# A change to a kernel

A Trainium2 kernel in raw Bass. Each change is traced through the code before it is run; then its result is given, and at the end why.

## The inputs

From the reference program:

~~~python
kernel_name = 'mk_hybrid_d1_jaxref_r8_c4e386'
~~~

The reference program's inputs, by name, type and shape:

~~~text
L0_attn_a_x: float32 [8, 512, 128]
L0_attn_a_W: float32 [400, 128]
L0_attn_b_Wq: float32 [128, 128]
L0_attn_b_Wk: float32 [128, 128]
L0_attn_b_Wv: float32 [128, 128]
L0_attn_b_Wgamma: float32 [128, 16]
L0_attn_b_Wf: float32 [128, 16]
L0_attn_b_Wg1: float32 [128, 8]
L0_attn_b_Wg2: float32 [8, 128]
L0_attn_b_Wo: float32 [128, 128]
L0_attn_b_norm_w: float32 [128]
L0_ffn_w_red: float32 [128, 16]
L0_ffn_wg: float32 [8, 16]
L0_ffn_w1: float32 [8, 128, 512]
L0_ffn_b1: float32 [8, 512]
L0_ffn_w2: float32 [8, 512, 128]
L0_ffn_b2: float32 [8, 128]
~~~

## The kernel

This version passes the check below. Parts that the changes do not touch are left out, as marked.

~~~python
from contextlib import ExitStack
import concourse.bass as bass
from concourse import mybir
F32 = mybir.dt.float32
BF16 = mybir.dt.bfloat16
I32 = mybir.dt.int32
ALU = mybir.AluOpType
ACT = mybir.ActivationFunctionType
AX = mybir.AxisListType
RMAX = bass.bass_isa.ReduceOp.max
P = 128
B, T, C = 8, 512, 128
H, HD = 16, 8
# ... lines 14 to 43 left out
CH = 8
NCH = T // CH
EPS_K = 1e-12
def attention(nc, x, xin, W, fs, keep, w_red, wg, b1, b2):
    with ExitStack() as ctx:
        def sb(name, shape, dt=F32):
            return ctx.enter_context(nc.sbuf_tensor("a_" + name, shape, dt))
# ... lines 51 to 56 left out
        wn = sb("wn", [P, 4, C])
# ... lines 58 to 134 left out
        TURN, QK, VALUES, SUMS, DECAY = 4, 6, 9, 15, 22
# ... lines 136 to 141 left out
        def _(sp):
# ... lines 143 to 145 left out
            def features(bb, k):
                for c, done in enumerate(("split_hi", "split_mid", "split_lo")):
                    sp.wait_ge(s[done], 2 * bb + 2)
                    for t, at in enumerate((Q_AT, K_AT)):
                        sp.dma_start(scratch[k, t, :, at[c], :],
                                     parts[:, t, c, :].unsqueeze(1).broadcast_to([P, len(range(NPARTS)[at[c]]), T]))\
# ... lines 152 to 187 left out
        def _(pool):
            st = 0
            def step(ins):
                nonlocal st
                st += 1
                ins.then_inc(s["c_step"], 1)
                pool.wait_ge(s["c_step"], st)
# ... lines 195 to 198 left out
            pool.wait_ge(s["c_step"], st)
# ... lines 200 to 206 left out
            pool.wait_ge(s["c_step"], st)
# ... lines 208 to 213 left out
            pool.wait_ge(s["c_step"], st)
# ... lines 215 to 225 left out
            pool.wait_ge(s["c_step"], st)
            pool.sem_inc(s["consts"], 1)
            def values_off(bb, k, j, first=False):
# ... lines 229 to 236 left out
                pool.tensor_tensor(
                    vo[:, vo_at(j, j + 1):vo_at(j, j + 1) + n, :, :],
                    vd[:, k, j, :, :].unsqueeze(1).broadcast_to([P, n, NP, 18]),
                    reach[:, :, j, j:NM - 1].rearrange("p a i -> p i a").unsqueeze(3)
                    .broadcast_to([P, n, NP, 18]), ALU.mult).then_inc(s["vo_done"], 1)
# ... lines 242 to 263 left out
            def add_half(b, k, hf):
                step = 5 * (2 * b + hf)
                pool.wait_ge(s["fin_step"], step + 3)
                pool.tensor_tensor(y[:, :, :, :], acc[:, :, :, 0:HD],
                                   rnorm[:, :, :].unsqueeze(3).broadcast_to([P, 16, 2, HD]), ALU.mult)\
# ... lines 269 to 354 left out
        def _(act):
            act.dma_start(wn[:, 0:3, :], W[0:3 * C, :].rearrange("(j p) c -> p j c", p=P)).then_inc(s["w_in"], 16)
            act.dma_start(wn[0:H, 3, :], W[3 * C:3 * C + H, :]).then_inc(s["w_in"], 16)
            act.wait_ge(s["w_in"], 32)
            act.activation(sq[:, :], wn[:, 0, :], ACT.Square, accum_out=wss[:, 0:1]).then_inc(s["guard_step"], 1)
            act.activation(dia_sb[:, 0, 0:C], wn[:, 1, :], ACT.Square, accum_out=wss[:, 1:2]).then_inc(s["guard_step"], 1)
# ... lines 361 to 364 left out
            def turned(bb):
                act.wait_ge(s["xnT_ps"], bb + 1)
                act.wait_ge(s["v_ps"], bb)
                act.activation(xnT[:, :], M0[:, :], ACT.Copy).then_inc(s["xnT_sb"], 1)
            def split_high(bb, t):
                act.wait_ge(s["qk_ps"], 2 * bb + t + 1)
                act.wait_ge(s["parts_out"], 96 * bb)
                act.activation(parts[:, t, 0, :], (M0, M1)[t][:, :], ACT.Copy).then_inc(s["split_hi"], 1)
            def split_mid(bb, t):
                act.wait_ge(s["split_rest"], 2 * bb + t + 1)
                act.activation(parts[:, t, 1, :], rest[:, t, :], ACT.Copy).then_inc(s["split_mid"], 1)
            def values(bb, k, q, first=False):
# ... lines 377 to 382 left out
                for par in range(2):
                    lo, hi = L * par, L * par + L
                    act.activation(
                        vd[lo:hi, k, 4 * q:4 * q + 4, :, 9 * par:9 * par + HD],
                        (M0, M1)[q][lo:hi, 0:288].rearrange("p (m c) -> p m c", c=72)[:, :, 0:64]
                        .rearrange("p m (a d) -> p m a d", d=HD), ACT.Copy).then_inc(s["v_sb"], 1)
# ... lines 389 to 417 left out
            def off_copy(b, hf):
# ... lines 419 to 421 left out
                act.activation(off_sb[:, hf, :], pOff[:, :], ACT.Copy).then_inc(s["off_done"], 1)
# ... lines 423 to 462 left out
            act.activation(here[:, 1:NM, :], here[:, 0:1, :].broadcast_to([KC, NM - 1, P]), ACT.Copy)\
                .then_inc(s["consts"], 1)
            act.activation(there[:, :, 1:NM, :], there[:, :, 0:1, :].broadcast_to([KC, NP, NM - 1, L]), ACT.Copy)\
# ... lines 466 to 483 left out
        def _(dve):
# ... lines 485 to 535 left out
            dve.tensor_scalar(wn[:, 0, :], wn[:, 0, :], guard[:, 1:2], None, ALU.mult).then_inc(s["w_scaled"], 1)
            def normalize(bb, first=False):
# ... lines 538 to 540 left out
                for i in range(TT):
                    j = TT * bb + i
                    dve.tensor_scalar(xn[:, i, :], x[:, bass.ds(j, 1), :].rearrange("p a c -> p (a c)"),
                                       mv[:, bass.ds(j, 1), 0:1].rearrange("p a c -> p (a c)"),
                                       rstd[:, 0, bass.ds(j, 1)], ALU.subtract, ALU.mult).then_inc(s["xn_done"], 1)
# ... lines 546 to 588 left out
            def reach_sums(bb):
# ... lines 590 to 594 left out
                dve.tensor_tensor(reach[:, :, :, :], b_cum[:, :, :].unsqueeze(2).broadcast_to([P, NP, NM, NM]),
                                  tail[:, :, :].unsqueeze(3).broadcast_to([P, NP, NM, NM]), ALU.add)\
# ... lines 597 to 617 left out
            def finish(b, k, hf, part):
# ... lines 619 to 627 left out
                if part == 0:
                    et = e_tok[:, k, :].rearrange("p (a x) -> p a x", x=4)[:, :, 2 * hf:2 * hf + 2].unsqueeze(3)\
                        .broadcast_to([P, 16, 2, 9])
# ... lines 631 to 635 left out
                if part == 3:
                    dve.tensor_tensor(y[:, :, :, :], acc[:, :, :, 0:HD],
                                      rnorm[:, :, :].unsqueeze(3).broadcast_to([P, 16, 2, HD]), ALU.mult)\
                        .then_inc(s["fin_step"], 1)
                if part == 4:
                    xs = x[:, bass.ds(TT * b, TT), :].rearrange("p i (a c) -> p (i a) c", c=32)[:, :, 16 * hf:16 * hf + 16]
# ... lines 642 to 716 left out
        def _(pe):
# ... lines 718 to 724 left out
            for j in range(3):
                pe.transpose(M0[:, P * j:P * j + P], wn[:, j, :], ident[:, :])
            pe.transpose(M0[:, 384:400], wn[0:H, 3, :], ident[0:H, 0:H]).then_inc(s["guard_step"], 1)
# ... lines 728 to 766 left out
            def decay_sums(bb, m):
# ... lines 768 to 780 left out
                pe.matmul(M[:, :].rearrange("p (a t) -> p a t", t=L), ident_b[:, :],
                          never[:, :].unsqueeze(1).broadcast_to([P, NP, L]), start=False, stop=True)\
                    .then_inc(s["decay_ps"], 1)
            def scores(b, k, n):
# ... lines 785 to 790 left out
                for Q in range(4):
                    p = 2 * Q + hf
                    at = L * (end - first) * (Q % 2)
                    for par in range(2):
                        lo, hi = L * par, L * par + L
                        ins = pe.matmul(pS[lo:hi, 2 * (n % 2) + Q // 2, at:at + L * (end - first)],
# ... lines 797 to 799 left out
            def attend(b, k, n):
# ... lines 801 to 813 left out
                for i in range(first, end):
                    for Q in range(4):
                        p = 2 * Q + hf
                        lo, hi = 32 * Q, 32 * Q + 18
                        wi = w[:, Q, L * (i - first):L * (i - first) + L]
# ... lines 819 to 889 left out
def experts(nc, x, xs_dram, ys_dram, s, keep, f, w_red, wg, w1, b1, w2, b2, out):
    with ExitStack() as ctx:
        def sb(name, shape, dt=F32):
            return ctx.enter_context(nc.sbuf_tensor(f"f{f}_" + name, shape, dt))
# ... lines 894 to 908 left out
        before = keep["before"]
# ... lines 910 to 970 left out
        def _(sp):
# ... lines 972 to 978 left out
            def ffn(f):
                sp.wait_ge(s["til_step"], 9 * f + 1)
                for e in range(E):
                    end = sp.value_load(fill[0:1, e:e + 1], min_val=0, max_val=(E - 1) * AREA + B * T)
                    sp.dma_start(xs_dram[f][bass.ds(end, ST), :].rearrange("(p a) c -> p (a c)", p=P),
# ... lines 984 to 987 left out
                def load(r, q):
                    j = SLOTS * r + q
                    g = NS * f + j
                    row = sp.value_load(rows[0:1, bass.ds(j, 1)], min_val=0, max_val=SPARE_ROW)
# ... lines 992 to 997 left out
                    sp.dma_start(xs[:, q, :, :], xs_dram[f][bass.ds(row, ST), :]
# ... lines 999 to 1001 left out
                    sp.dma_start(w1s[:, q, :], w1[bass.ds(e, 1), :, :].rearrange("e p f -> p (e f)"))\
# ... lines 1003 to 1005 left out
                    sp.dma_start(w2s[:, q, :, :], w2[bass.ds(e, 1), :, :].rearrange("e (k p) d -> p (e k) d", p=P))\
                        .then_inc(ws_in[q], 16)
                    sp.dma_start(bias[:, q, :], biasT[:, bass.ds(e, 1), :].rearrange("p e k -> p (e k)")).then_inc(ws_in[q], 16)
# ... lines 1009 to 1029 left out
        def _(pool):
            def ffn(f):
# ... lines 1032 to 1034 left out
                for i in range(NT):
# ... lines 1036 to 1038 left out
                    pool.indirect_dma_start(xs_dram[f][:, :], bass.IndirectOffsetOnAxis(ap=pos[:, i:i + 1], axis=0),
                                            xa[:, i, :], None).then_inc(s["scat_done"], 16)
                def give_back(r, q):
                    pool.wait_ge(s["o_sb"], NS * f + SLOTS * r + q + 1)
                    pool.sem_inc(s["give"], 1)
                    for a in range(NC2):
                        pool.indirect_dma_start(ys_dram[f][:, :], bass.IndirectOffsetOnAxis(ap=who[:, q, a:a + 1], axis=0),
# ... lines 1046 to 1053 left out
        def _(act):
# ... lines 1055 to 1057 left out
            def ffn(f):
                act.wait_ge(s["f_consts"], 1)
                act.activation(grid(oh, 0)[:, :, 0], area_at[:, :], ACT.Copy).then_inc(s["carry"], 1)
# ... lines 1061 to 1064 left out
                def turned(g):
# ... lines 1066 to 1069 left out
                    act.activation(rT[:, g % 2, :], (bA, bB)[g % 2][:, :], ACT.Copy).then_inc(s["rT_sb"], 1)
                def carry(g):
# ... lines 1072 to 1075 left out
                    act.activation(grid(oh, g + 1)[:, :, 0], grid(cinc, g)[:, :, tiles_of(g)], ACT.Copy).then_inc(s["carry"], 1)
# ... lines 1077 to 1087 left out
                def x_copy(r, q, late=True):
# ... lines 1089 to 1092 left out
                    act.activation(xsT[:, q % 2, :], bA[:, 0:ST], ACT.Copy).then_inc(s["x_sb"], 1)
# ... lines 1094 to 1116 left out
        def _(dve):
# ... lines 1118 to 1166 left out
            def choose(g):
# ... lines 1168 to 1170 left out
                tb = top[:, at].unsqueeze(2).broadcast_to([P, n, E])
# ... lines 1172 to 1177 left out
                dve.tensor_tensor(hit[:, at, :], hit[:, at, :], pref[:, :].unsqueeze(1).broadcast_to([P, n, E]),
# ... lines 1179 to 1184 left out
                dve.tensor_tensor(grid(oh, g)[:, :, 1:], pref[:, :].unsqueeze(2).broadcast_to([P, E, n]),
                                  first[:, at].unsqueeze(1).broadcast_to([P, E, n]), ALU.is_equal)\
# ... lines 1187 to 1205 left out
            def tiles():
# ... lines 1207 to 1216 left out
                step(dve.tensor_tensor(more[:, :, :], total.unsqueeze(2).broadcast_to([P, E, nk]), k_at[:, :, :],
# ... lines 1218 to 1221 left out
                step(dve.tensor_tensor(past[:, :, :], tile_at[:, :].unsqueeze(2).broadcast_to([P, NS, E]),
                                       ends[:, :].unsqueeze(1).broadcast_to([P, NS, E]), ALU.is_ge))
                step(dve.tensor_tensor(past_r[:, :, :], past[:, :, :],
                                       rest_e[:, :].unsqueeze(1).broadcast_to([P, NS, E]), ALU.mult))
# ... lines 1226 to 1401 left out
def delta_rule(nc, x, row_in, counted, Wq, Wk, Wv, Wgamma, Wf, Wg1, Wg2, Wo, norm_w):
    with ExitStack() as ctx:
        def sb(name, shape, dt=F32):
            return ctx.enter_context(nc.sbuf_tensor("d_" + name, shape, dt))
# ... lines 1406 to 1413 left out
        for n in """cc_step c_consts stat_done rstd_step rstd_ready cw_in cn_done
            p_ps p_sb kp_done kd_ps gp_ps fg_in v_in knorm_sq knorm_step
            fg_sig decay_step prod_done sums_done qk_red w_step kpp_sb chain fetched act_step po_mul sum_ps o_red o_last
            gate_sig wo_step ot_ps oy_ps ost_step o_rstd o_sqrt ost_done""".split():
            s[n] = sem("d_" + n)
        (k_in, k_in_0), (q_in, q_in_0), (cs_ps, cs_ps_0) = counted
        og_done = [sem(f"og_done{k}") for k in range(2)]
        cq_out, cf_out = ([sem(f"{n}{k}") for k in range(2)] for n in ("cq_out", "cf_out"))
        o_out = [(cq_out[k], 8 * B) for k in range(2)] + [(cf_out[k], 16 * B) for k in range(2)]
        ident = sb("ident", [P, P])
        ones = sb("ones", [P, P])
        stats = sb("stats", [P, NT, 6])
        mv = sb("mv", [P, NT, 2])
        rstd = sb("rstd", [P, 4, NT])
        wqkv = sb("wqkv", [P, 3, C])
        wfg = sb("wfg", [P, 2 * H + HD])
        wg2 = sb("wg2", [2 * H + HD, C])
        wo = sb("wo", [P, C])
        nw = sb("nw", [P, 1])
        wo_c = sb("wo_c", [P, C])
        og = sb("og", [P, 3, T])
        eps_ln = sb("eps_ln", [P, 1])
        gate = sb("gate", [P, B, T])
        Q = sb("Q", [P, HD, CH, NCH])
        K = sb("K", [P, HD, CH, NCH])
        W = sb("W", [P, HD, CH, NCH])
        V = sb("V", [P, HD, CH, NCH])
        fg = sb("fg", [P, 2, T])
        alpha = sb("alpha", [P, T])
        beta = sb("beta", [P, T])
        G = sb("G", [P, CH, CH + 1, NCH])
        LL = sb("LL", [P, CH, CH, NCH])
        QQ = sb("QQ", [P, CH, CH, NCH])
        pb_d = sb("pb_d", [P, CH * HD * NCH])
        pb_p = sb("pb_p", [P, CH * HD * NCH])
        cn = pb_d[:, 0:2 * T].rearrange("p (k i c) -> p k i c", k=2, c=C)
        act3 = (og, pb_d[:, 2 * T:5 * T].rearrange("p (i t) -> p i t", t=T))
        cT = (pb_p[:, 0:T], pb_p[:, T:2 * T])
        fgl = (pb_p[0:2 * H, 2 * T:3 * T], pb_p[0:2 * H, 3 * T:4 * T])
        O = LL[:, :, :, :].rearrange("p j i c -> p (j i c)").rearrange("p (d t) -> p d t", t=T)
        og_flat = og[:, :, :].rearrange("p i t -> p (i t)")
        n_pu = HD * CH * (HD + 1)
        pu = og_flat[:, 0:2 * n_pu].rearrange("p (a v j k) -> p a v j k", a=2, v=HD, j=CH)
        ahead = og_flat[:, 2 * n_pu:2 * n_pu + 4 * CH * HD].rearrange("p (a i x) -> p a i x", a=2, i=2)
        g_flat = G[:, :, :, :].rearrange("p j i c -> p (j i c)")
        ob_a = g_flat[:, n_pu:n_pu + B * T // 2].rearrange("p (b t) -> p b t", b=B)
        ob_b = g_flat[:, n_pu + B * T // 2:n_pu + 3 * B * T // 4].rearrange("p (b t) -> p b t", b=B)
# ... lines 1461 to 1466 stand in the diff
        omv = sb("omv", [P, NT, 2])
        ors = sb("ors", [P, 2, NT])
        c0 = psum("c0", [P, T])
        c1 = psum("c1", [P, T])
        c2 = psum("c2", [P, T])
        c3 = psum("c3", [P, T])
        c4 = psum("c4", [P, T])
        c5 = psum("c5", [P, T])
        c6 = psum("c6", [P, T])
        c7 = psum("c7", [P, T])
        S = [t[:, 0:HD * HD].rearrange("p (v k) -> p v k", k=HD) for t in (c0, c1)]
        X = [t[:, 0:HD * CH].rearrange("p (v j) -> p v j", j=CH) for t in (c2, c3)]
        block = ctx.enter_context(nc.Block())
        def item(kind, b):
            at = 5 * b + 1 + ("q", "T", "k", "v", "f").index(kind)
            if kind == "T":
                return at - 5 if b else 0
            return at - 1 if b == B - 1 and kind != "q" else at
        def bank(kind, b):
            return (c0, c1, c2)[item(kind, b) % 3]
        N_ITEMS = item("f", B - 1) + 1
        pick = LL[:, :, :, :].rearrange("p j i c -> p (j i c)")[:, 0:2 * P - H]
        kd_in = [G[:, :, :, :].rearrange("p j i c -> p (j i c)")[:, 2304 * k:2304 * k + 2304] for k in range(2)]
        kd_sum = ((c3[:, :], 0), (c4[:, :], 512), (c6[:, :], 1024), (c7[:, 0:256], 1536), (c5[:, :], 1792))
        rn_of = W[:, :, :, :].rearrange("p d j c -> p (d j c)")
        N_KK = 5
        QK = [(j, lo, min(4, j + 1 - lo)) for j in range(CH) for lo in range(0, j + 1, 4)]
        banks = (c0, c1, c2, c3, c4, c5, c6, c7)
        def slot(k):
            return (c0, c1, c2, c5, c6, c7)[k // 2][:, 256 * (k % 2):256 * (k % 2) + 256]
        def qk_total(k, n):
            return slot(k)[:, 0:NCH * n].rearrange("p (i c) -> p i c", c=NCH)
        KW = [(i, lo, min(4, CH - lo)) for i in range(CH - 1) for lo in range(i, CH, 4)]
        PIECES = [("qk",) + p for p in QK] + [("kw",) + p for p in KW]
        KW_AT = len(QK)
        def held(g, n):
            return (pb_d, pb_p)[g // 2 % 2][:, 2048 * (g % 2):2048 * (g % 2) + 512 * n]
        def kw_total(i):
            return banks[3 + i % 2]
        UNITS = [(0, 0), (1, 0), (0, 1), (1, 1), (2, 0), (2, 1), (3, 0), (3, 1)]
# ... lines 1507 to 1515 left out
        def _(sp):
# ... lines 1517 to 1530 left out
            def relayout():
                for b in range(B):
# ... lines 1533 to 1540 left out
                    if b == 5:
                        to_heads(0, Q, 0, 4, q_in)
# ... lines 1543 to 1549 left out
                to_heads(0, Q, 4, 8, q_in)
                to_heads(2, V, 0, 4, s["v_in"])
                to_heads(2, V, 4, 8, s["v_in"])
            def back():
                o_rows = o_dram.rearrange("b (h d) t -> (b h) d t", d=HD)
                for k, (lo, hi, groups) in enumerate(((0, T // 2, 8), (T // 2, 3 * T // 4, 12), (3 * T // 4, T, 16))):
                    sp.wait_ge(s["o_red"], groups)
                    if k == 2:
                        sp.wait_ge(s["o_last"], 2)
                    sp.dma_start(o_rows[:, :, lo:hi], O[:, :, lo:hi]).then_inc(o_out[k][0], 16)
                    sp.wait_ge(o_out[k][0], o_out[k][1] + 16)
                    if k == 0:
                        for q in range(4):
                            sp.dma_start(ob_a[:, 2 * q:2 * q + 2, :],
                                         o_dram[2 * q:2 * q + 2, :, lo:hi].rearrange("b p t -> p b t"))\
                                .then_inc(row_in[q], 16)
                    else:
                        for h in range(2):
                            sp.dma_start((ob_b, ob_c)[k - 1][:, 4 * h:4 * h + 4, :],
                                         o_dram[4 * h:4 * h + 4, :, lo:hi].rearrange("b p t -> p b t"))\
                                .then_inc(row_in[2 * k + 2 + h], 16)
            relayout()
            back()
        @block.gpsimd
        def _(pool):
            st = 0
            def step(ins):
                nonlocal st
                st += 1
                ins.then_inc(s["cc_step"], 1)
                pool.wait_ge(s["cc_step"], st)
            step(pool.memset(ident[:, :], 0.0))
            step(pool.memset(ones[:, :], 1.0 / C))
            step(pool.memset(eps_ln[:, :], EPS_LN))
            step(pool.memset(pick[:, :], 0.0))
            step(pool.memset(pick[:, P - H:P], 1.0))
            step(pool.affine_select(out=pick[:, P - H:P], in_=pick[:, P - H:P], compare_op=ALU.is_ge, fill=0.0,
                                    base=0, pattern=[[-HD, H]], channel_multiplier=1))
            step(pool.affine_select(out=pick[:, P - H:P], in_=pick[:, P - H:P], compare_op=ALU.is_ge, fill=0.0,
                                    base=HD - 1, pattern=[[HD, H]], channel_multiplier=-1))
            step(pool.memset(QQ[:, :, :, :].rearrange("p j i c -> p (j i c)"), 0.0))
            pool.affine_select(out=ident[:, :], in_=ident[:, :], compare_op=ALU.not_equal, fill=1.0,
                               base=0, pattern=[[-1, P]], channel_multiplier=1).then_inc(s["c_consts"], 1)
# ... lines 1593 to 1604 stand in the diff
                pool.tensor_tensor(po[:, 8:16],
                                   QQ[:, :, :, bass.ds(c, 1)].rearrange("p j i c -> p i (j c)").unsqueeze(3)
# ... lines 1607 to 1612 stand in the diff
                for a in range(8):
                    outputs(r, a)
            for a in range(8):
# ... lines 1616 to 1622 stand in the diff
                        .then_inc(og_done[0], 1)
        @block.scalar
        def _(act):
            act.wait_ge(s["rstd_step"], 1)
            act.activation(rstd[:, 2, :], rstd[:, 1, :], ACT.Sqrt).then_inc(s["rstd_step"], 1)
            def turned(b):
                act.wait_ge(s["p_ps"], item("T", b) + 1)
                act.activation(cT[b % 2].rearrange("p (j c) -> p j c", j=CH),
                               bank("T", b)[:, :].rearrange("p (c j) -> p j c", j=CH), ACT.Copy).then_inc(s["p_sb"], 1)
            def silu(i, b):
                kind = "qkv"[i]
                act.wait_ge(s["p_ps"], item(kind, b) + 1)
                act.activation(act3[b % 2][:, i, :], bank(kind, b)[:, :], ACT.Silu).then_inc(s["p_sb"], 1)
            turned(0)
            for b in range(B):
                if b >= 2:
                    act.wait_ge(cf_out[b % 2], 32 * (b // 2))
                    act.wait_ge(cq_out[b % 2], 16 * (b // 2))
                    act.wait_ge(s["kp_done"], b - 1)
                silu(0, b)
                if b + 1 < B:
                    turned(b + 1)
                silu(1, b)
                silu(2, b)
                act.wait_ge(s["p_ps"], item("f", b) + 1)
                act.activation(gate[2 * H:2 * H + HD, b, :].rearrange("p (c j) -> p c j", j=CH),
                               bank("f", b)[2 * H:2 * H + HD, :].rearrange("p (j c) -> p c j", j=CH), ACT.Copy)
                act.activation(fgl[b % 2], bank("f", b)[0:2 * H, :], ACT.Copy).then_inc(s["p_sb"], 1)
            act.wait_ge(s["kd_ps"], B)
            act.activation(rn_of[:, T:2 * T], c5[:, :], ACT.Sqrt).then_inc(s["knorm_sq"], 1)
# ... lines 1653 to 1658 stand in the diff
                    .then_inc(s["kpp_sb"], 1)
            act.wait_ge(s["kpp_sb"], CH - 1)
            def keep_out(r, a, chunks=4):
                g = 2 * r + a
                act.wait_ge(s["sum_ps"], g + 1)
                act.activation(O[:, :, bass.ds(4 * CH * g, CH * chunks)],
                               (c5, c6)[a][:, 0:64 * chunks].rearrange("p (t v) -> p v t", v=HD), ACT.Copy)\
                    .then_inc(s["o_red"], 1)
            def fetch(c, at):
                act.activation(g_ahead[:, at:at + 1], G[:, CH - 1, 0, bass.ds(c, 1)], ACT.Copy)
                act.activation(ahead[:, at, 0].rearrange("p (k j) -> p k j", k=HD),
                               K[:, :, :, bass.ds(c, 1)].rearrange("p k j c -> p k (j c)"), ACT.Copy)
                act.activation(pu[:, at, :, :, HD], V[:, :, :, bass.ds(c, 1)].rearrange("p v j c -> p v (j c)"), ACT.Copy)
                act.activation(ahead[:, at, 1].rearrange("p (j k) -> p j k", j=CH),
                               W[:, :, :, bass.ds(c, 1)].rearrange("p d j c -> p j (d c)"), ACT.Copy)\
                    .then_inc(s["fetched"], 1)
            def serve(r, a, last=False):
                c = 8 * r + a
                early = isinstance(r, int) and 8 * r + a < 2
                act.wait_ge(s["chain"], 4 * c + 2)
                act.activation(ps[:, :, :, CH], S[a % 2], ACT.Copy, scale=g_ahead[:, a % 2:a % 2 + 1])\
                    .then_inc(s["act_step"], 1)
                if not early:
                    act.wait_ge(s["po_mul"], 2 * c - 3)
                act.activation(s_sb[:, a % 2].rearrange("p k v -> p v k"), S[a % 2], ACT.Copy)\
                    .then_inc(s["act_step"], 1)
                if not (last and a == 7):
                    act.wait_ge(s["act_step"], 3 * c + 1)
                    fetch(c + 1, (a + 1) % 2)
                act.wait_ge(s["chain"], 4 * c + 4)
                if not early:
                    act.wait_ge(s["po_mul"], 2 * c - 2)
                act.activation(x_sb[:, a % 2].rearrange("p j v -> p v j"), X[a % 2], ACT.Copy)\
                    .then_inc(s["act_step"], 1)
            def gate_of(b):
                act.wait_ge(s["gp_ps"], b + 1)
                act.activation(gate[:, b, :], (c4, c7)[b % 2][:, :], ACT.Sigmoid).then_inc(s["gate_sig"], 1)
            def round_of(r, first=False, last=False):
                for a in range(8):
# ... lines 1698 to 1715 left out
        def _(dve):
# ... lines 1717 to 1741 left out
            def key_products(b):
                k = act3[b % 2][:, 1, :].rearrange("p (j c) -> p j c", j=CH)
                to = kd_in[b % 2]
                def square(lo, j, i, n):
                    dve.tensor_tensor(to[:, lo:lo + NCH * n * n].rearrange("p (j i c) -> p j i c", j=n, i=n),
                                      k[:, j:j + n, :].unsqueeze(2).broadcast_to([P, n, n, NCH]),
                                      k[:, i:i + n, :].unsqueeze(1).broadcast_to([P, n, n, NCH]), ALU.mult)
# ... lines 1749 to 1767 left out
            def product(g):
# ... lines 1769 to 1771 left out
                if kind == "kw":
                    dve.tensor_tensor(held(g, n).rearrange("p (i d c) -> p i d c", d=HD, c=NCH),
                                      LL[:, j, lo:lo + n, :].unsqueeze(2).broadcast_to([P, n, HD, NCH]),
                                      K[:, :, lo:lo + n, :].rearrange("p d i c -> p i d c"), ALU.mult)\
                        .then_inc(s["prod_done"], 1)
                else:
                    dve.tensor_tensor(held(g, n).rearrange("p (d i c) -> p d i c", d=HD, c=NCH),
                                      K[:, :, lo:lo + n, :], Q[:, :, j:j + 1, :].broadcast_to([P, HD, n, NCH]), ALU.mult)\
                        .then_inc(s["prod_done"], 1)
            dn = 0
            def dstep(ins):
                nonlocal dn
                dn += 1
                ins.then_inc(s["decay_step"], 1)
                dve.wait_ge(s["decay_step"], dn)
            f, gm, rn = fg[:, 0, :], fg[:, 1, :], rn_of[:, T:2 * T]
            fj = f.rearrange("p (j c) -> p j c", j=CH)
            aj = alpha[:, :].rearrange("p (j c) -> p j c", j=CH)
# ... lines 1790 to 1797 left out
            dstep(dve.scalar_tensor_tensor(alpha[:, :], f, -1.0, f, ALU.mult, ALU.mult))
            dstep(dve.tensor_tensor(alpha[:, :], alpha[:, :], gm, ALU.mult))
            dstep(dve.tensor_copy(G[:, 0, 0, :], fj[:, 0, :]))
            dve.wait_ge(s["knorm_step"], 2)
            dstep(dve.tensor_copy(G[:, :, :, :].rearrange("p j i c -> p (j i) c")[:, 1:CH * CH + CH:CH + 2, :],
                                  rn.rearrange("p (j c) -> p j c", j=CH)))
            dstep(dve.tensor_tensor(alpha[:, :], alpha[:, :], rn, ALU.mult))
            for j in range(1, CH):
                dstep(dve.tensor_tensor(G[:, j, 0:j + 1, :], G[:, j - 1, 0:j + 1, :],
                                        fj[:, j:j + 1, :].broadcast_to([P, j + 1, NCH]), ALU.mult))
            dstep(dve.tensor_copy(bj[:, 0, :], aj[:, 0, :]))
            dstep(dve.tensor_tensor(bj[:, 1:CH, :], aj[:, 1:CH, :], G[:, 0:CH - 1, 0, :], ALU.mult))
            for j in range(1, CH):
                dve.tensor_tensor(LL[:, j, 0:j, :], G[:, j - 1, 1:j + 1, :], aj[:, j:j + 1, :].broadcast_to([P, j, NCH]),
                                  ALU.mult).then_inc(s["decay_step"], 1)
# ... lines 1813 to 1815 left out
            dve.wait_ge(s["decay_step"], dn)
            def key_sums(at, j, i, n):
                dve.tensor_tensor(LL[:, j:j + n[0], i:i + n[1], :],
                                  at.rearrange("p (j i c) -> p j i c", j=n[0], i=n[1]),
                                  LL[:, j:j + n[0], i:i + n[1], :], ALU.mult).then_inc(s["qk_red"], 1)
            key_sums(c3[:, :], 4, 0, (2, 4))
            key_sums(c4[:, :], 6, 0, (2, 4))
            key_sums(c6[:, 0:256], 2, 0, (2, 2))
            key_sums(c6[:, 256:512], 6, 4, (2, 2))
            pairs = LL[:, :, :, :].rearrange("p j i c -> p (j i) c")[:, CH:CH * CH:2 * CH + 2, :]
            dve.tensor_tensor(pairs, c7[:, 0:256].rearrange("p (j c) -> p j c", c=NCH), pairs, ALU.mult)\
                .then_inc(s["qk_red"], 1)
            dve.wait_ge(s["p_ps"], N_ITEMS)
            dve.wait_ge(k_in, k_in_0 + 48)
            dve.wait_ge(q_in, q_in_0 + 32)
            for g in range(4):
                product(g)
            dve.wait_ge(s["knorm_step"], 2)
            dve.tensor_tensor(W[:, :, :, :].rearrange("p d j c -> p d (j c)"), K[:, :, :, :].rearrange("p d j c -> p d (j c)"),
                              beta[:, :].unsqueeze(1).broadcast_to([P, HD, T]), ALU.mult).then_inc(s["w_step"], 1)
            wn = 1
            dve.wait_ge(s["qk_red"], N_KK)
            dve.wait_ge(s["w_step"], wn)
            for i in range(1, CH - 1):
                m = CH - 1 - i
                t = og[:, 0:2, :].rearrange("p a t -> p (a t)")[:, 0:NCH * m * i]\
                    .rearrange("p (j l c) -> p j l c", l=i, c=NCH)
                dve.wait_ge(s["w_step"], wn)
                dve.tensor_tensor(t, LL[:, i + 1:CH, i:i + 1, :].broadcast_to([P, m, i, NCH]),
                                  LL[:, i:i + 1, 0:i, :].broadcast_to([P, m, i, NCH]), ALU.mult).then_inc(s["w_step"], 1)
                dve.wait_ge(s["w_step"], wn + 1)
                dve.tensor_tensor(LL[:, i + 1:CH, 0:i, :], LL[:, i + 1:CH, 0:i, :], t, ALU.add).then_inc(s["w_step"], 1)
                wn += 2
                product(3 + i)
            product(10)
            product(11)
            dve.wait_ge(s["w_step"], wn)
            for i in range(CH - 1):
                dve.tensor_tensor(LL[:, i, i + 1:CH, :], LL[:, i + 1:CH, i, :], G[:, CH - 1, i + 2:CH + 1, :], ALU.mult)\
                    .then_inc(s["w_step"], 1)
            dve.tensor_copy(LL[:, :, :, :].rearrange("p j i c -> p (j i) c")[:, 0:CH * CH:CH + 1, :],
                            G[:, CH - 1, 1:CH + 1, :]).then_inc(s["w_step"], 1)
            wn += CH
# ... lines 1859 to 1869 stand in the diff
                dve.wait_ge(s["sums_done"], (k | 1) + 1)
                dve.tensor_tensor(QQ[:, j, lo:lo + n, :], qk_total(k, n), G[:, j, lo + 1:lo + n + 1, :], ALU.mult)\
                    .then_inc(s["qk_red"], 1)
            dve.wait_ge(s["qk_red"], N_KK + len(QK))
            for i in range(1, CH):
                m = CH - i
                t = og[:, 0:2, :].rearrange("p a t -> p (a t)")[:, 0:NCH * m * i]\
                    .rearrange("p (j l c) -> p j l c", l=i, c=NCH)
                if KW_AT + 4 + i < len(PIECES):
                    product(KW_AT + 4 + i)
                dve.wait_ge(s["w_step"], wn)
                dve.tensor_tensor(t, QQ[:, i:CH, i:i + 1, :].broadcast_to([P, m, i, NCH]),
                                  LL[:, i:i + 1, 0:i, :].broadcast_to([P, m, i, NCH]), ALU.mult).then_inc(s["w_step"], 1)
                dve.wait_ge(s["w_step"], wn + 1)
                dve.tensor_tensor(QQ[:, i:CH, 0:i, :], QQ[:, i:CH, 0:i, :], t, ALU.add).then_inc(s["w_step"], 1)
                wn += 2
            dve.wait_ge(s["prod_done"], len(PIECES))
            dve.tensor_tensor(K[:, :, CH - 1, :], K[:, :, CH - 1, :],
                              G[:, CH - 1, CH:CH + 1, :].broadcast_to([P, HD, NCH]), ALU.mult).then_inc(s["w_step"], 1)
            wn += 1
            dve.wait_ge(s["w_step"], wn)
            dve.wait_ge(s["v_in"], 32)
            dve.wait_ge(s["kpp_sb"], CH - 1)
            def chain(r, a):
                c = 4 * r + a
                n = 4 * c
                at = a % 2
                k_c = ahead[:, at, 0].rearrange("p (k j) -> p k j", k=HD)
                w_c = ahead[:, at, 1].rearrange("p (j k) -> p j k", j=CH)
                dve.wait_ge(s["fetched"], c + 1)
                dve.wait_ge(s["chain"], n + 1)
                dve.tensor_tensor(pu[:, at, :, :, 0:HD], w_c.unsqueeze(1).broadcast_to([P, HD, CH, HD]),
                                  S[at].unsqueeze(2).broadcast_to([P, HD, CH, HD]), ALU.mult)\
                    .then_inc(s["chain"], 1)
                if not (isinstance(r, int) and 4 * r + a < 2):
                    dve.wait_ge(s["act_step"], 3 * c - 3)
                dve.wait_ge(s["chain"], n + 2)
                dve.tensor_reduce(X[at], pu[:, at], AX.X, ALU.add).then_inc(s["chain"], 1)
                dve.wait_ge(s["chain"], n + 3)
                dve.tensor_tensor(ps[:, :, :, 0:CH], k_c.unsqueeze(1).broadcast_to([P, HD, HD, CH]),
                                  X[at].unsqueeze(2).broadcast_to([P, HD, HD, CH]), ALU.mult).then_inc(s["chain"], 1)
                dve.wait_ge(s["act_step"], 3 * c + 1)
                dve.wait_ge(s["chain"], n + 4)
                dve.tensor_reduce(S[1 - at], ps[:, :, :, :], AX.X, ALU.add).then_inc(s["chain"], 1)
            dve.memset(c0[:, 0:HD * HD], 0.0).then_inc(s["w_step"], 1)
            dve.wait_ge(s["w_step"], wn + 1)
            dve.sem_inc(s["chain"], 1)
            for a in range(4):
                chain(0, a)
            with dve.Fori(1, NCH // 4) as r:
                for a in range(4):
                    chain(r, a)
            def last_sum(a):
                c = NCH - 4 + a
                dve.wait_ge(s["po_mul"], 2 * c + 2)
                dve.tensor_reduce(O[:, :, CH * c:CH * c + CH].rearrange("p v j -> p j v"),
                                  products_of(NCH // 4 - 1, a).rearrange("p k j v -> p j v k"), AX.X, ALU.add)\
                    .then_inc(s["o_last"], 1)
            def gated(t, k, h, at):
                b4 = slice(4 * h, 4 * h + 4)
                dve.wait_ge(row_in[2 * k + 2 + h], 32)
                dve.tensor_tensor(t[:, b4, :], t[:, b4, :], gate[:, b4, at:at + P], ALU.mult).then_inc(og_done[1], 1)
            def moments(u):
                tp = turned_in[u % 3]
                dve.wait_ge(s["ot_ps"], u + 1)
                for k in range(4):
                    ins = dve.bn_stats(ost[:, 4 * u + k, :], tp[:, P * k:P * k + P])
                ins.then_inc(s["stat_done"], 1)
                dve.wait_ge(s["stat_done"], 2 * NT + u + 1)
                for k in range(4):
                    ins = dve.bn_aggr(omv[:, 4 * u + k, :], ost[:, 4 * u + k, :])
                ins.then_inc(s["ost_step"], 1)
            def add_in(u):
                i, h = UNITS[u]
                yp = mapped_in[u % 3]
                at = slice(4 * u, 4 * u + 4)
                dve.wait_ge(s["o_sqrt"], u + 1)
                dve.reciprocal(ors[:, 1, at], ors[:, 0, at]).then_inc(s["o_rstd"], 1)
                dve.wait_ge(s["oy_ps"], u + 1)
                dve.wait_ge(s["o_rstd"], u + 1)
                for k in range(4):
                    j = TT * (4 * h + k) + i
# ... lines 1952 to 1958 stand in the diff
            for h in range(2):
                gated(ob_b, 1, h, T // 2)
            for u in range(1, len(UNITS)):
                if u == 6:
                    for h in range(2):
                        gated(ob_c, 2, h, 3 * T // 4)
                moments(u)
                add_in(u - 1)
            add_in(len(UNITS) - 1)
        @block.tensor
        def _(pe):
            pe.wait_ge(s["c_consts"], 1)
            pe.wait_ge(s["cw_in"], 144)
            def room(kind, b):
                n = item(kind, b)
                if n >= 3:
                    pe.wait_ge(s["p_sb"], n - 2)
            def turn(b):
                room("T", b)
                pe.wait_ge(s["cn_done"], TT * b + TT)
                for i in range(TT):
                    ins = pe.transpose(bank("T", b)[:, P * i:P * i + P], cn[:, b % 2, i, :], ident[:, :])
                ins.then_inc(s["p_ps"], 1)
            def project(kind, b, rows, w):
                room(kind, b)
                pe.wait_ge(s["p_sb"], item("T", b) + 1)
                pe.matmul(bank(kind, b)[0:rows, :], w, cT[b % 2], start=True, stop=True).then_inc(s["p_ps"], 1)
            def key_sums(b):
                pe.wait_ge(s["kp_done"], b + 1)
                for to, lo in kd_sum:
                    ins = pe.matmul(to, pick[:, P - H - H * b:2 * P - H - H * b], kd_in[b % 2][:, lo:lo + to.shape[1]],
                                    start=(b == 0), stop=(b == B - 1))
                ins.then_inc(s["kd_ps"], 1)
            turn(0)
            for b in range(B):
                project("q", b, P, wqkv[:, 0, :])
                if b + 1 < B:
                    turn(b + 1)
                project("k", b, P, wqkv[:, 1, :])
                project("v", b, P, wqkv[:, 2, :])
# ... lines 1999 to 2003 left out
            def sums(g):
                kind, j, lo, n = PIECES[g]
                pe.wait_ge(s["prod_done"], g + 1)
# ... lines 2007 to 2018 left out
            pe.wait_ge(s["wo_step"], 1)
            pe.matmul(c7[:, 2 * C:3 * C], ones[:, :], wo[:, :], start=True, stop=True).then_inc(cs_ps, 1)
            for g in range(len(PIECES)):
                if g == 6:
                    pe.wait_ge(s["qk_red"], N_KK)
                    pe.wait_ge(s["knorm_sq"], 1)
                if g == 10:
                    pe.wait_ge(s["wo_step"], 2)
                sums(g)
            pe.wait_ge(s["qk_red"], N_KK + len(QK))
            pe.wait_ge(s["kpp_sb"], CH - 1)
            def add_up(r, a, chunks=4):
                g = 2 * r + a
                pe.wait_ge(s["po_mul"], 8 * g + 2 * chunks)
                if not (isinstance(r, int) and r == 0):
                    pe.wait_ge(s["o_red"], g - 1)
                po = (pb_p, pb_d)[a][:, 0:1024 * chunks].rearrange("p (c k x) -> p k c x", k=16, x=64)
                for k in range(16):
                    ins = pe.matmul((c5, c6)[a][:, 0:64 * chunks].rearrange("p (c x) -> p c x", x=64), ident[:, :],
                                    po[:, k], start=(k == 0), stop=(k == 15))
                ins.then_inc(s["sum_ps"], 1)
            def map_unit(u):
                i, h = UNITS[u]
                tp, yp = turned_in[u % 3], mapped_in[u % 3]
                if i < 2:
                    pe.wait_ge(og_done[0], 2 * h + 2)
                else:
                    pe.wait_ge(og_done[1], 2 * (i - 2) + h + 1)
                if u == 1:
                    pe.wait_ge(s["chain"], 4 * NCH + 1)
                    pe.wait_ge(s["act_step"], 3 * NCH)
                if u >= 3:
                    pe.wait_ge(s["ost_step"], u - 2)
                for k in range(4):
                    ins = pe.transpose(tp[:, P * k:P * k + P], o_tile(i, 4 * h + k), ident[:, :])
                ins.then_inc(s["ot_ps"], 1)
                if u >= 3:
                    pe.wait_ge(s["ost_done"], u - 2)
                for k in range(4):
                    ins = pe.matmul(yp[:, P * k:P * k + P], o_tile(i, 4 * h + k), wo_c[:, :], start=True, stop=True)
# ... lines 2059 to 2065 stand in the diff
                gate_of(b)
            add_up(0, 0)
            for b in range(6, B):
                gate_of(b)
            add_up(0, 1)
            with pe.Fori(1, NCH // 8 - 1) as r:
                for a in range(2):
                    add_up(r, a)
            add_up(NCH // 8 - 1, 0)
            map_unit(0)
            add_up(NCH // 8 - 1, 1, chunks=2)
            for u in range(1, len(UNITS)):
                map_unit(u)
def build(nc, xin, W, Wq, Wk, Wv, Wgamma, Wf, Wg1, Wg2, Wo, norm_w, w_red, wg, w1, b1, w2, b2, out):
    with ExitStack() as ctx:
        def sb(name, shape, dt=F32):
            return ctx.enter_context(nc.sbuf_tensor(name, shape, dt))
        def sem(name):
            return ctx.enter_context(nc.semaphore(name))
        xs_dram = [nc.dram_tensor(f"xs_dram{i}", [E * AREA, C + 1], F32, kind="Internal").ap() for i in range(2)]
        ys_dram = [nc.dram_tensor(f"ys_dram{i}", [B * T + SLOTS * ST, C], F32, kind="Internal").ap() for i in range(2)]
        x = sb("x", [P, NT, C])
        s = {}
        for n in """f_consts fc_step stat_done root_done rstd_step xnf_done
            rT_ps rT_sb carry rank_step id_done who_done give lg_ps lg_step lg_exp rank_ps pos_step pos_done til_step fill_done rows_done
            zero_done scat_done x_ps x_sb h_ps h_sb y_ps y_sb o_ps o_sb add_done
            x_out fw_in wg_step wgT_ps wgT_sb""".split():
            s[n] = sem("f_" + n)
        for n, m in (("xs_in", SLOTS), ("ws_in", SLOTS), ("ys_out", SLOTS), ("row_in", B)):
            s[n] = [sem(f"f_{n}{k}") for k in range(m)]
        keep = {
            "ident": sb("ident", [P, P]),
            "before": sb("before", [P, P]),
            "ones": sb("ones", [P, P]),
            "blank": sb("blank", [P, NC2, C + 1]),
            "w_gate": sb("w_gate", [P, E]),
            "pref": sb("pref", [P, E]),
            "restart_e": sb("restart_e", [P, 2, E * (1 + GT)]),
            "tile_at": sb("tile_at", [P, NS]),
            "area_at": sb("area_at", [P, E]),
# ... lines 2106 to 2137 left out
~~~

## The check

Each version is built for the chip and then run in the instruction-level simulator with its race detector on. The run must end, and the outputs must be finite and agree with the reference within bounds. A version can fail by a data race, a semaphore race, a deadlock, NaN or inf, wrong values, a read of memory that it has not written, or a refusal by the build. The simulator fills memory that was never written with NaN and refuses most reads of bytes that still belong to an earlier tile.

## Change 1, to the kernel above

~~~diff
--- before.py
+++ after.py
@@ -1461,6 +1461,7 @@
         ob_c = fg[:, :, :].rearrange("p i t -> p (i t)").rearrange("p (b t) -> p b t", b=B)
         ps = G[:, :, :, :].rearrange("p j i c -> p (j i c)")[:, 0:n_pu].rearrange("p (v k j) -> p v k j", v=HD, k=HD)
         g_ahead = sb("g_ahead", [P, 2])
+        qd = sb("qd", [P, 2, HD, CH])
         s_sb = sb("s_sb", [P, 2, HD, HD])
         x_sb = sb("x_sb", [P, 2, CH, HD])
         ost = sb("ost", [P, NT, 6])
@@ -1593,12 +1594,16 @@
             def outputs(r, a):
                 c = 8 * r + a
                 po = products_of(a // 4, a % 4)
+                pool.tensor_tensor(qd[:, a % 2], Q[:, :, :, bass.ds(c, 1)].rearrange("p k j c -> p k (j c)"),
+                                   alpha[:, :].rearrange("p (j c) -> p j c", j=CH)[:, :, bass.ds(c, 1)]
+                                   .rearrange("p j c -> p (j c)").unsqueeze(1).broadcast_to([P, HD, CH]), ALU.mult)\
+                    .then_inc(s["cc_step"], 1)
+                pool.wait_ge(s["cc_step"], st + 1 + c)
                 pool.wait_ge(s["act_step"], 3 * c + 2)
                 if a % 4 == 0 and not (isinstance(r, int) and r == 0):
                     pool.wait_ge(s["sum_ps"], 2 * r + a // 4 - 1)
                 pool.tensor_tensor(po[:, 0:8],
-                                   Q[:, :, :, bass.ds(c, 1)].rearrange("p k j c -> p k (j c)").unsqueeze(3)
-                                   .broadcast_to([P, HD, CH, HD]),
+                                   qd[:, a % 2].unsqueeze(3).broadcast_to([P, HD, CH, HD]),
                                    s_sb[:, a % 2].unsqueeze(2).broadcast_to([P, HD, CH, HD]), ALU.mult)\
                     .then_inc(s["po_mul"], 1)
                 pool.wait_ge(s["act_step"], 3 * c + 3)
@@ -1607,6 +1612,7 @@
                                    .broadcast_to([P, CH, CH, HD]),
                                    x_sb[:, a % 2].unsqueeze(2).broadcast_to([P, CH, CH, HD]), ALU.mult)\
                     .then_inc(s["po_mul"], 1)
+            pool.wait_ge(s["gate_sig"], 1)
             for a in range(8):
                 outputs(0, a)
             with pool.Fori(1, NCH // 8 - 1) as r:
@@ -1616,7 +1622,7 @@
                 outputs(NCH // 8 - 1, a)
                 if a < 4:
                     if a == 0:
-                        pool.wait_ge(s["gate_sig"], B)
+                        pool.wait_ge(s["gate_sig"], B + 1)
                     pool.wait_ge(row_in[a], 32)
                     two = slice(2 * a, 2 * a + 2)
                     pool.tensor_tensor(ob_a[:, two, :], ob_a[:, two, :], gate[:, two, 0:T // 2], ALU.mult)\
@@ -1653,6 +1659,9 @@
             act.wait_ge(s["fg_in"], 32)
             act.activation(fg[:, :, :].rearrange("p a t -> p (a t)"), fg[:, :, :].rearrange("p a t -> p (a t)"),
                            ACT.Sigmoid).then_inc(s["fg_sig"], 1)
+            act.wait_ge(s["decay_step"], 7 + 3 * (CH - 1))
+            act.activation(alpha[:, :].rearrange("p (j c) -> p j c", j=CH), G[:, :, 0, :], ACT.Copy)\
+                .then_inc(s["gate_sig"], 1)
             for i in range(CH - 1):
                 act.wait_ge(s["sums_done"], KW_AT + max(k for k, p in enumerate(KW) if p[0] == i) + 1)
                 act.activation(K[:, :, i, :], kw_total(i)[:, :].rearrange("p (d c) -> p d c", d=HD), ACT.Copy)\
@@ -1859,11 +1868,6 @@
             dve.wait_ge(s["w_step"], wn)
             for g in range(KW_AT, KW_AT + 3):
                 product(g)
-            dve.wait_ge(s["prod_done"], KW_AT)
-            dve.tensor_tensor(Q[:, :, :, :], Q[:, :, :, :],
-                              G[:, :, 0, :].unsqueeze(1).broadcast_to([P, HD, CH, NCH]), ALU.mult)\
-                .then_inc(s["w_step"], 1)
-            wn += 1
             product(KW_AT + 3)
             product(KW_AT + 4)
             for k, (j, lo, n) in enumerate(QK):
@@ -1952,7 +1956,7 @@
                     ins = dve.scalar_tensor_tensor(x[:, j, :], yp[:, P * k:P * k + P], ors[:, 1, 4 * u + k:4 * u + k + 1],
                                                    x[:, j, :], ALU.mult, ALU.add)
                 ins.then_inc(s["ost_done"], 1)
-            dve.wait_ge(s["gate_sig"], B)
+            dve.wait_ge(s["gate_sig"], B + 1)
             last_sum(2)
             moments(0)
             last_sum(3)
@@ -2059,7 +2063,7 @@
                 ins.then_inc(s["oy_ps"], 1)
             def gate_of(b):
                 if b >= 2:
-                    pe.wait_ge(s["gate_sig"], b - 1)
+                    pe.wait_ge(s["gate_sig"], b)
                 pe.matmul((c4, c7)[b % 2][:, :], wg2[2 * H:2 * H + HD, :], gate[2 * H:2 * H + HD, b, :],
                           start=True, stop=True).then_inc(s["gp_ps"], 1)
             for b in range(6):
~~~

### Trace

1. Hunks, in order.
- `qd = sb("qd", [P, 2, HD, CH])`: a new SBUF buffer of 2*8*8*4 = 512 bytes per partition.
- `outputs`: a new Pool multiply of a `Q` column by an `alpha` column into `qd[:, a % 2]`. It increments `cc_step` and is followed by a wait for `st + 1 + c`. The first `po` multiply now reads `qd`.
- Pool gains `pool.wait_ge(s["gate_sig"], 1)` before the outputs, and its later wait goes from `B` to `B + 1`.
- ACT gains a wait on `decay_step` for 28 and a copy of `G[:, :, 0, :]` into `alpha`, which increments `gate_sig`.
- DVE loses `wait_ge(prod_done, KW_AT)`, the in-place `Q *= G[:, :, 0, :]`, its `w_step` increment and `wn += 1`.
- The DVE `gate_sig` wait becomes `B + 1`, and the PE wait in `gate_of` goes from `b - 1` to `b`.

2. Shapes and legality. `Q[:, :, :, c]` becomes [128, 8, 8] over k and j. `alpha` viewed as (j c) gives [128, 8, 1], then [128, 8], then a broadcast to [128, 8, 8] over k. `qd[:, 0]` is [128, 8, 8]. The later operand `qd[...].unsqueeze(3)` broadcasts to [128, 8, 8, 8], the shape of the operand it replaces. All of these are fp32 in SBUF, which Pool may access. The total SBUF space cannot be formed from the printed lines; growth is 512 bytes.

3. Values. The old form was Q[k,j,c]*G[j,0,c] times s. The new form computes the same product into `qd` and then multiplies by s. `product` for the "qk" pieces read `Q` before the in-place scaling, and it still sees unscaled `Q`. No other printed reader wants scaled `Q`. The arithmetic agrees.

4. Is 28 reachable, and is `alpha` dead by then? Printed `decay_step` increments: three before the `knorm_step` wait (two on `alpha`, one copy into `G`), then the diagonal copy and `alpha*rn`, making 5. The `G` loop adds 7, the two `bj` instructions add 2, and the `LL` loop adds 7, for 21. The constant is 7 + 3*7 = 28, so 7 more must come from lines 1790 to 1797 or 1813 to 1815, which are left out. A second increment per `LL` trip would fit exactly. The printed readers of `alpha` are the `bj` pair and the `LL` loop. If 28 is the final count, all of them have finished. This part rests on unseen lines, and no fault follows from the printed ones.

5. Is G column 0 intact at the ACT copy? The `G` loop is finished by then. The first later overwrite is `ps`, floats 0 to 575 of `G`, written by ACT in `serve` and by DVE in `chain`. DVE enters it only after `dve.wait_ge(s["kpp_sb"], CH - 1)`, and those increments come from ACT instructions behind the new copy. The Trainium skill's PSUM page calls the ScalarE queue strict FIFO, so the copy precedes them. This one is ordered.

6. `gate_sig` counts. ACT issues the alpha copy first (1), then `gate_of(0)` to `gate_of(7)`, reaching 9 = B + 1. For b = 2, PE waits for 2, which means alpha plus gate 0, the previous user of `c4`. For b = 7 it waits for 7, which means gates 0 to 5, and gate 5 freed `c7`. All increments come from one engine, so no wait can be met by a different increment.

7. `cc_step`. The printed `step` calls are three memsets, two `pick` memsets, two affine selects and the `QQ` memset, so `st` = 8. The `ident` select increments `c_consts` instead. At c = 0 the wait is 9 after one increment. At c = 8 (r = 1, a = 0) it is 17, and at c = 63 it is 72. Each matches its own increment.

8. `qd` reuse. At c = 2, `qd[:, 0]` is overwritten while the first `po` multiply of c = 0 may have been its reader. Pool has already waited for `cc_step` 10, the completion of the c = 1 `qd` multiply, which was issued after that reader. Each Q7 core runs its own share in order, and completion needs all eight cores, so the reader is finished. The read after the write is covered by the `cc_step` wait between them.

9. `w_step`. The removed increment and its `wn += 1` go together, so the next waits on `wn` are consistent. The removed `prod_done` wait protected only `Q` against the in-place write, which is gone too.

10. Who has filled `Q` before the moved read? Formerly Pool's first read of `Q` stood behind `pool.wait_ge(s["act_step"], 3 * c + 2)`. For c = 0 that is 2, and ACT's increments to it wait for `chain` 2, which DVE makes after `dve.wait_ge(q_in, q_in_0 + 32)`. The scaling by DVE also sat after that wait. Now the `qd` multiply stands before the `act_step` wait, so at c = 0 the only new gate is `gate_sig` >= 1.

11. Does `gate_sig` >= 1 imply that the DMAs into `Q` have landed? It implies `fg_in` 32 and `decay_step` 28. DVE's decay instructions all precede `dve.wait_ge(s["decay_step"], dn)`, then come `key_sums`, `wait_ge(s["p_ps"], N_ITEMS)`, the `k_in` wait, and only then the `q_in` wait. The decay work therefore does not carry `q_in`. The `fg` inputs are separate DMAs. SP issues `to_heads(0, Q, 4, 8, q_in)` near the end of `relayout`, with no printed wait for `q_in` behind it. The skill's DMA page says DMAs through one queue are not ordered and that only the full completion count proves the data landed. `fg_in` thus cannot stand in for `q_in`.

12. Could another path close it? Pool's setup steps wait only for `cc_step`. The `knorm_step` and `kd_ps` chain comes from key products, which need projections and not the relaid `Q`. Lines 1790 to 1797 are unseen, but the printed `q_in` wait stands after them. Nothing printed orders the DMA write of `Q[:, :, :, 0]` before Pool's c = 0 read.

13. How wide is it? At c = 1 Pool has passed `act_step` 3, whose chain goes through DVE's `q_in` wait, so a middle trip such as c = 32 and the last, c = 63, are covered. Only the first read is exposed. `alpha` at c = 0 is covered by `gate_sig`.

14. Weighing. Counts, shapes and values hold as far as printed. The one fault found is the unordered first read of `Q` against the `q_in` DMAs, present whatever the actual timing. The many decay instructions may let the data arrive first, so the numbers might well be right, but a detector that looks for ordering should report it. The forecast is a data race on `Q` between the relayout DMA and the first Pool `qd` multiply. The remaining doubt is an ordering hidden in left-out lines.

Verdict before the run: it fails with a data race (chance of passing: 23 in 100).

### Result

The version deadlocked.

~~~text
DeadlockException: Deadlock detected!
simulate(): machine quiescent with 50 timeline(s) still parked — deadlock:
  core 0 I-10366: parked on SemWait { wait: SyncWait { sync_type: semaphore, id: 235, ant_name: Some("d_o_red"), wait_mode: sem_ge_imm, wait_value: Some(8), wait_reg: None }, receive_overhead_ns: 0 }
  core 0 I-10405: parked on SemWait { wait: SyncWait { sync_type: semaphore, id: 237, ant_name: Some("d_gate_sig"), wait_mode: sem_ge_imm, wait_value: Some(1), wait_reg: None }, receive_overhead_ns: 35 }
  core 0 I-10832: parked on SemWait { wait: SyncWait { sync_type: semaphore, id: 224, ant_name: Some("d_decay_step"), wait_mode: sem_ge_imm, wait_value: Some(28), wait_reg: None }, receive_overhead_ns: 8 }
[cut]
~~~

## Trying a fix

The cut message shows ACT parked on `d_decay_step` for 28, Pool on `d_gate_sig` for 1, and SP on `d_o_red` for 8. Only the new alpha copy, behind ACT's wait, supplies the first `gate_sig`. Printed DVE increments are 5, 7 in the `G` loop, 2 on `bj` and 7 in the `LL` loop: 21, or 7 + 2 * (CH - 1). The change wrote 3 * (CH - 1); likely the left-out lines do not supply seven more. ACT needs proof that the `alpha` readers are finished. The first `key_sums` stand behind DVE's wait for `dn`, so `qk_red` at `N_KK` gives it without guessing a total. Steps 10 to 13 also hold: Pool's first `qd` multiply lacks `q_in`, so it needs the wait that DVE has.

~~~diff
--- before.py
+++ after.py
@@ -1614,4 +1614,5 @@
                     .then_inc(s["po_mul"], 1)
             pool.wait_ge(s["gate_sig"], 1)
+            pool.wait_ge(q_in, q_in_0 + 32)
             for a in range(8):
                 outputs(0, a)
@@ -1660,5 +1661,5 @@
             act.activation(fg[:, :, :].rearrange("p a t -> p (a t)"), fg[:, :, :].rearrange("p a t -> p (a t)"),
                            ACT.Sigmoid).then_inc(s["fg_sig"], 1)
-            act.wait_ge(s["decay_step"], 7 + 3 * (CH - 1))
+            act.wait_ge(s["qk_red"], N_KK)
             act.activation(alpha[:, :].rearrange("p (j c) -> p j c", j=CH), G[:, :, 0, :], ACT.Copy)\
                 .then_inc(s["gate_sig"], 1)
~~~

The four `key_sums` and the `pairs` multiply need no ACT instruction behind the new wait, so ACT passes once the decay work is done and raises `gate_sig`. The `q_in` wait orders the relayout of `Q` before Pool's first read, and SP needs nothing from Pool's outputs for it. No buffer or increment is added. The remaining risk is a reader of `alpha` or scaled `Q` in left-out lines, or a report on the reuse of `qd`; both look unlikely. Chance of passing: 85 in 100.

The patched version passed the check.

The pass confirms that ACT's `qk_red` wait ends the deadlock; the patched version was not run on a chip. The patch cures the fault and keeps the change. It orders slightly more than needed: the copy also waits for the four `key_sums` and the `pairs` multiply, though the `K` copies behind it already did through PE. The two runs together also bear out the guess that the left-out lines do not supply seven more. In the patched version ACT waits at the same place and DVE still gets through the decay work and the `key_sums`, so the count ahead of them stays below 28. The exact total of 21 rests on the left-out lines and was not shown, and the `q_in` wait was not tested alone.

## Why change 1 failed

The rule is arithmetic: a `wait_ge` above everything that its producers ever add never returns. The printed lines give 21 increments against 28, and the message shows ACT parked there. A chip would hang at the same wait.

Before the change no printed line wrote the total of `decay_step` by hand. DVE waited for `dn`, which `dstep` counts up with each of its own increments; the `LL` loop increments directly, and what is added to `dn` for it is not printed. No printed line overwrote `alpha` once the `bj` pair and the `LL` loop had read it.

The second rule was not reached by the failing run and comes from the code: a DMA's data may be read only once the DMA is known to be complete, as it is behind its full completion count. Pool's first read of `Q` used to stand behind `act_step`, and so, through `chain`, behind DVE's `q_in` wait. The moved read left that order at c = 0.

The trace in hindsight. Step 4 held the answer. It counted 21 against 28, then supposed "A second increment per `LL` trip would fit exactly" and went on. The printed shape spoke against that: the 7 in the constant is matched by the seven single steps, and only two loops of `CH - 1` are printed, the `LL` loop with one `.then_inc(s["decay_step"], 1)` per trip. The factor 3 had no third printed loop behind it, so deadlock deserved most of the weight.

Step 14 then took the counts as sound as far as printed. Step 6's arithmetic is right only once the first `gate_sig` increment happens.

The race of steps 10 to 13 was forecast as what the run would report, but Pool stops at `pool.wait_ge(s["gate_sig"], 1)` before it can read `Q`. From the printed lines the missing order at c = 0 looks real, but no run tested it alone. The patched version does not have it, since Pool there waits for `q_in_0 + 32` before the outputs.

To carry over. When a change adds a wait on an existing step counter, total the increments into single steps and loops and match each term of the constant to one of them. A shortfall is a probable deadlock, to be ranked ahead of any race in code that stands behind that wait.
